# A change to a kernel

A Trainium2 kernel in Tile for eight cores. Each change is traced through the code before it is run; then its result is given, and at the end why.

## The inputs

From the reference program:

~~~python
kernel_name = 'mk_conv_preact_d1_conv_nchw512_2eafdf'
def setup_float32(seed: int = 0):
    np.random.seed(seed)
    _w = jnp.asarray
    def _rec_inputs():
        import jax
        import jax.numpy as jnp
        _gk = jax.random.key(0)
        x = -0.0002928 + 1 * jax.random.normal(jax.random.fold_in(_gk, 1), (8, 512, 32, 32), jnp.float32)
        return x
    x = _rec_inputs()
    def _L0_conv_setup():
        import jax, jax.numpy as jnp
        import numpy as np
        B, C1, C2, N, F, HEADS, E = (8, 512, 512, 2, 32, 4, 0.5)
        C = int(C2 * E)
        HD = C // HEADS
        BN_EPS = 0.001
        def conv2d(x, w, pad):
            return jax.lax.conv_general_dilated(x, w, (1, 1), [(pad, pad), (pad, pad)], dimension_numbers=('NCHW', 'OIHW', 'NCHW'))
        def bn_eval(x, p):
            g, b, m, v = p
            s = (g / jnp.sqrt(v + BN_EPS))[:, None, None]
            return (x - m[:, None, None]) * s + b[:, None, None]
        def cbs(x, w, p, pad):
            return jax.nn.silu(bn_eval(conv2d(x, w, pad), p))
        def bot_attention(x, qkv_w, rw, rh):
            b, c, h, w = x.shape
            hw = h * w
            qkv = conv2d(x, qkv_w, 0).reshape(b, 3, HEADS, HD, hw)
            q, k, v = (qkv[:, 0], qkv[:, 1], qkv[:, 2])
            r = (rw + rh).reshape(1, HEADS, HD, hw)
            logits = jnp.einsum('bhdi,bhdj->bhij', q, k + r) * HD ** (-0.5)
            a = jax.nn.softmax(logits, axis=-1)
            out = jnp.einsum('bhij,bhdj->bhdi', a, v)
            return out.reshape(b, c, h, w)
        key = jax.random.key(0)
        ks = iter(jax.random.split(key, 32))
        def nrm(shape, s=0.05):
            return jax.random.normal(next(ks), shape, jnp.float32) * s
        def bnp(cc):
            return jnp.stack([1.0 + 0.1 * jax.random.normal(next(ks), (cc,), jnp.float32), 0.1 * jax.random.normal(next(ks), (cc,), jnp.float32), 0.1 * jax.random.normal(next(ks), (cc,), jnp.float32), 0.5 + jax.random.uniform(next(ks), (cc,), jnp.float32)])
        return {'x': jax.random.normal(next(ks), (B, C1, F, F), jnp.float32), 'cv1_w': nrm((2 * C, C1, 1, 1)), 'cv1_bn': bnp(2 * C), 'cv2_w': nrm((C2, (2 + N) * C, 1, 1)), 'cv2_bn': bnp(C2), 'm_cv1_w': nrm((N, C, C, 3, 3)), 'm_cv1_bn': jnp.stack([bnp(C) for _ in range(N)]), 'm_qkv_w': nrm((N, 3 * C, C, 1, 1)), 'm_rw': jax.random.normal(next(ks), (N, 1, HEADS, HD, 1, F), jnp.float32), 'm_rh': jax.random.normal(next(ks), (N, 1, HEADS, HD, F, 1), jnp.float32), 'm_cv2_w': nrm((N, C, C, 1, 1)), 'm_cv2_bn': jnp.stack([bnp(C) for _ in range(N)])}
    _L0_conv_all = _L0_conv_setup()
    _L0_conv_in = {k: v for k, v in _L0_conv_all.items() if k in ('cv1_w', 'cv1_bn', 'cv2_w', 'cv2_bn', 'm_cv1_w', 'm_cv1_bn', 'm_qkv_w', 'm_rw', 'm_rh', 'm_cv2_w', 'm_cv2_bn', )}
    del _L0_conv_all
    return {
        "x": x,
        "L0_conv_cv1_w": _L0_conv_in["cv1_w"],
        "L0_conv_cv1_bn": _L0_conv_in["cv1_bn"],
        "L0_conv_cv2_w": _L0_conv_in["cv2_w"],
        "L0_conv_cv2_bn": _L0_conv_in["cv2_bn"],
        "L0_conv_m_cv1_w": _L0_conv_in["m_cv1_w"],
        "L0_conv_m_cv1_bn": _L0_conv_in["m_cv1_bn"],
        "L0_conv_m_qkv_w": _L0_conv_in["m_qkv_w"],
        "L0_conv_m_rw": _L0_conv_in["m_rw"],
        "L0_conv_m_rh": _L0_conv_in["m_rh"],
        "L0_conv_m_cv2_w": _L0_conv_in["m_cv2_w"],
        "L0_conv_m_cv2_bn": _L0_conv_in["m_cv2_bn"],
    }
def setup_inputs():
    return {k: jnp.asarray(v).astype(jnp.bfloat16) for k, v in setup_float32(0).items()}
~~~

## The kernel

This version passes the check below.

~~~python
from contextlib import ExitStack
import concourse.bass as bass
from concourse import mybir
from concourse.libnrt import PhysicalAddress
from concourse.masks import make_identity
from concourse.replica_groups import get_dma_mask_from_physical, logical_to_physical_core_id
BF = mybir.dt.bfloat16
F32 = mybir.dt.float32
ACT = mybir.ActivationFunctionType
ALU = mybir.AluOpType
ENG = mybir.EngineType
GROUPS = [list(range(8))]
def input_shard_spec():
    mesh = ("core_a", "core_b", "hbm")
    return {
        "x": (mesh, None, None, None),
        "L0_conv_m_cv1_w": ("core_a", "core_b", "hbm", None, None),
        "L0_conv_m_qkv_w": ("core_a", "core_b", "hbm", None, None),
        "L0_conv_m_cv2_w": ("core_a", "core_b", "hbm", None, None),
        "L0_conv_cv2_w": (("core_a", "core_b"), "hbm", None, None),
    }
def kernel(tc, ins, outs):
    with ExitStack() as es:
        K(tc, ins, outs[0], es).run()
class K:
    def __init__(self, tc, ins, out, es):
        self.tc, self.nc, self.ins, self.out, self.es = tc, tc.nc, ins, out, es
        pool = lambda name, bufs, **k: es.enter_context(tc.tile_pool(name=name, bufs=bufs, **k))
        self.cp = pool("cp", 1)
        self.pp = pool("pp", 2)
        PS = bass.MemoryType.PSUM
        self.psS = pool("psS", 2, space=PS)
        self.psA = pool("psA", 1, space=PS)
        self.psM = pool("psM", 3, space=PS)
        self.dr = pool("dr", 1, space=bass.MemoryType.DRAM)
    def pS(self, dt=F32, shape=(128, 2, 512)):
        return self.psS.tile(list(shape), dt, name="pS", tag="pS")
    def pA(self):
        return self.psA.tile([128, 4, 65], F32, name="pA", tag="pA")
    def pA_warm(self):
        return self.psA.tile([128, 512], F32, name="pA", tag="pA")
    def pM(self, dt=F32, shape=(128, 512)):
        return self.psM.tile(list(shape), dt, name="pM", tag="pM")
    def load(self):
        nc, cp, ins = self.nc, self.cp, self.ins
        self.x_sb = cp.tile([128, 4, 1024], BF, name="x_sb")
        xv = ins["x"][0].rearrange("(t p) h w -> p t (h w)", p=128)
        self.m1n = m1n = cp.tile([128, 1152], BF, name="m1n", tag="v", bufs=2)
        self.w1n = w1n = cp.tile([128, 4, 512], BF, name="w1n", tag="q", bufs=2)
        self.qkn = qkn = cp.tile([128, 3, 128], BF, name="qkn")
        self.m2n = m2n = cp.tile([128, 128], BF, name="m2n")
        self.c2n = c2n = cp.tile([128, 512], BF, name="c2n", tag="ship", bufs=2)
        self.bnn = bnn = cp.tile([64, 128], BF, name="bnn")
        self.rw = cp.tile([128, 2, 2, 32], BF, name="rw")
        self.rh = cp.tile([128, 2, 2, 32], BF, name="rh")
        nc.sync.dma_start(m1n[:], ins["L0_conv_m_cv1_w"][0].rearrange("o i a b -> o (i a b)"))
        for t in range(4):
            (nc.sync if t % 2 else nc.scalar).dma_start(self.x_sb[:, t], xv[:, t])
        nc.scalar.dma_start(w1n[:], ins["L0_conv_cv1_w"].rearrange("(t p) i a b -> p t (i a b)", p=128))
        nc.sync.dma_start(bnn[0:16], ins["L0_conv_cv1_bn"].rearrange("k (t p) -> (k t) p", p=128))
        nc.sync.dma_start(bnn[16:32], ins["L0_conv_cv2_bn"].rearrange("k (t p) -> (k t) p", p=128))
        nc.sync.dma_start(bnn[32:48], ins["L0_conv_m_cv1_bn"].rearrange("n k (t p) -> (n k t) p", p=128))
        nc.sync.dma_start(bnn[48:64], ins["L0_conv_m_cv2_bn"].rearrange("n k (t p) -> (n k t) p", p=128))
        nc.sync.dma_start(qkn[:], ins["L0_conv_m_qkv_w"][0].rearrange("(j o) i a b -> o j (i a b)", j=3))
        nc.sync.dma_start(m2n[:], ins["L0_conv_m_cv2_w"][0].rearrange("o i a b -> o (i a b)"))
        nc.sync.dma_start(c2n[:], ins["L0_conv_cv2_w"].rearrange("o i a b -> o (i a b)"))
        for n in range(2):
            nc.sync.dma_start(self.rw[:, n], ins["L0_conv_m_rw"][n].rearrange("z (t e) d a b -> (z e d) t (a b)", e=2))
            nc.sync.dma_start(self.rh[:, n], ins["L0_conv_m_rh"][n].rearrange("z (t e) d a b -> (z e d) t (a b)", e=2))
    def warm(self, n):
        for _ in range(n):
            self.nc.tensor.matmul(self.wps[:], self.wz[:, 0:128], self.wz[:], start=True, stop=True)
    def constants(self):
        nc, cp = self.nc, self.cp
        self.RC = cp.tile([128, 64], F32, name="RC")
        self.nrc = 0
        self.late = []
        self.step = 0
        self.ones = cp.tile([128, 16], BF, name="ones")
        nc.vector.memset(self.ones[:], 1.0)
        self.wz = cp.tile([128, 512], BF, name="wz", tag="z")
        nc.vector.memset(self.wz[:], 0.0)
        self.wps = self.pA_warm()
        self.ident = ident = cp.tile([128, 128], BF, name="ident")
        make_identity(nc, ident[:])
        self.gm = gm = cp.tile([128, 128], F32, name="gm", tag="ship", bufs=2)
        nc.gpsimd.memset(gm[:], 1.0 / 16.0)
        gm3 = gm[:].rearrange("p (a b) -> p a b", b=16)
        nc.gpsimd.affine_select(out=gm3, in_=gm3, compare_op=ALU.is_ge, fill=0.0, base=0,
                                pattern=[[-16, 8], [0, 16]], channel_multiplier=1)
        nc.gpsimd.affine_select(out=gm3, in_=gm3, compare_op=ALU.is_ge, fill=0.0, base=15,
                                pattern=[[16, 8], [0, 16]], channel_multiplier=-1)
        self.eps = cp.tile([128, 2], F32, name="eps")
        nc.vector.memset(self.eps[:, 0:1], 1e-5)
        nc.vector.memset(self.eps[:, 1:2], 1e-3)
        self.tiny = cp.tile([128, 1], F32, name="tiny")
        nc.scalar.activation(self.tiny[:], self.eps[:, 0:1], ACT.Sqrt)
        for y in self.yp:
            for r in (0, 33):
                nc.gpsimd.memset(y[:, :, r, :], 0.0)
                nc.gpsimd.memset(y[:, :, 1:33, r], 0.0)
        self.y0 = cp.tile([128, 2, 1024], BF, name="y0")
    def bn_transpose(self):
        self.pbn = self.pS(BF, (128, 64))
        self.nc.tensor.transpose(self.pbn[:], self.bnn[:], self.ident[0:64, 0:64])
    def bn_gather(self):
        nc, cp, pbn = self.nc, self.cp, self.pbn
        self.prm = prm = cp.tile([128, 4, 16], F32, name="prm")
        nc.vector.tensor_copy(prm[:, :, 0:8].rearrange("p k (a t) -> p a k t", a=2),
                              pbn[:, 0:32].rearrange("p (a k t) -> p a k t", a=2, k=4))
        for i in range(2):
            nc.vector.tensor_copy(prm[:, :, 8 + 4 * i:12 + 4 * i].rearrange("p k (n t) -> p n k t", n=2),
                                  pbn[:, 32 + 16 * i:48 + 16 * i].rearrange("p (n k t) -> p n k t", n=2, k=4))
        self.bnt = cp.tile([128, 16], F32, name="bntmp")
        nc.scalar.activation(self.bnt[:], prm[:, 3], ACT.Sqrt, bias=self.eps[:, 1:2])
    def bn_params(self):
        nc, cp = self.nc, self.cp
        g, b, m, v = (self.prm[:, k] for k in range(4))
        self.hs = hs = cp.tile([128, 16], F32, name="hs")
        self.hb = hb = cp.tile([128, 16], F32, name="hb")
        self.fs = fs = cp.tile([128, 16], F32, name="fs")
        self.fb = fb = cp.tile([128, 16], F32, name="fb")
        tmp = self.bnt
        nc.vector.reciprocal(tmp[:], tmp[:])
        nc.vector.tensor_tensor(fs[:], tmp[:], g, op=ALU.mult)
        nc.vector.tensor_tensor(tmp[:], fs[:], m, op=ALU.mult)
        nc.vector.tensor_tensor(fb[:], b, tmp[:], op=ALU.subtract)
        self.ns = ns = cp.tile([128, 16], F32, name="ns")
        nc.gpsimd.tensor_scalar(hs[:], fs[:], 0.5, 0.0, op0=ALU.mult, op1=ALU.add)
        nc.gpsimd.tensor_scalar(ns[:], fs[:], -0.5, 0.0, op0=ALU.mult, op1=ALU.add)
        nc.gpsimd.tensor_scalar(hb[:], fb[:], 0.5, 0.0, op0=ALU.mult, op1=ALU.add)
    def wino_weights(self):
        nc, pp = self.nc, self.pp
        w = self.m1n[:].rearrange("o (i a b) -> o b a i", a=3, b=3)
        t = pp.tile([128, 3, 128], F32, name="P", tag="P", bufs=5)
        self.u12 = u = pp.tile([128, 2, 3, 128], BF, name="P", tag="P", bufs=5)
        nc.gpsimd.tensor_tensor(t[:], w[:, 0], w[:, 2], op=ALU.add)
        nc.gpsimd.tensor_tensor(u[:, 0], t[:], w[:, 1], op=ALU.add)
        nc.gpsimd.tensor_tensor(u[:, 1], t[:], w[:, 1], op=ALU.subtract)
    def prep_weights(self, i):
        nc = self.nc
        if i == 0:
            w = self.m1n[:].rearrange("o (i a b) -> o b a i", a=3, b=3)
            blocks = [w[:, b, a] for b in (0, 2) for a in range(3)]
        elif i == 1:
            blocks = [self.u12[:, b, a] for b in range(2) for a in range(3)]
        else:
            blocks = [self.qkn[:, j] for j in range(3)] + [self.m2n[:]] + [self.c2n[:, 128 * k:128 * k + 128] for k in range(4)]
        nb = len(blocks)
        pw = self.pS(BF, (128, 16, 128))
        for b in range(nb):
            nc.tensor.transpose(pw[:, b], blocks[b], self.ident[:])
        if i == 1:
            nc.scalar.mul(self.mine[i], pw[:, 0:nb], 0.5)
        else:
            nc.scalar.copy(self.mine[i], pw[:, 0:nb])
    def send_weights(self, i):
        cc, every = self.cc, self.every
        inc = cc.remote_dma_broadcast_einops(every[i][:], self.mine[i].rearrange("p a b -> p (a b)"),
                                             remote_sem=cc.sems[i], repeat="R p f -> S p R f")
        return inc
    def w_conv(self, n, kt, j, dy, m):
        i, half = (0, j // 3) if j in (0, 3) else (1, j - 1)
        c = 128 * (3 * half + dy)
        return self.every[i][:, 4 * n + 2 * m + kt, c:c + 128]
    def w_qk(self, n, kt, j, m):
        ot = 2 * j + m
        return self.every[2][:, 4 * n + 2 * (ot // 3) + kt, 128 * (ot % 3):128 * (ot % 3) + 128]
    def w_v(self, n, kt):
        return self.every[2][:, 4 * n + 2 + kt, 128:384]
    def w_m2(self, n, kt, m):
        return self.every[2][:, 4 * n + 2 * m + kt, 384:512]
    def w_c2(self, kt, m):
        c = 512 + 128 * (kt % 4)
        return self.every[2][:, 2 * m + kt // 4, c:c + 128]
    def cv1_weights(self, kt):
        nc = self.nc
        pw = self.pM(BF, (128, 512))
        for ot in range(4):
            nc.tensor.transpose(pw[:, 128 * ot:128 * ot + 128], self.w1n[:, ot, 128 * kt:128 * kt + 128], self.ident[:])
        nc.scalar.copy(self.w1T[:, kt], pw[:])
    def gn_stats(self):
        nc, cp, x_sb = self.nc, self.cp, self.x_sb
        st = cp.tile([128, 3, 2, 6], F32, name="st")
        self.mv = mv = cp.tile([128, 4, 2], F32, name="mv")
        junk = cp.tile([128, 1024], BF, name="junk", tag="rr")
        self.sq = sq = cp.tile([128, 4], F32, name="sq")
        for t in (0, 1, 2):
            for h in range(2):
                nc.vector.bn_stats(st[:, t, h], x_sb[:, t, 512 * h:512 * h + 512])
            nc.vector.bn_aggr(mv[:, t], st[:, t].rearrange("p a b -> p (a b)"))
        nc.scalar.activation(junk[:], x_sb[:, 3], ACT.Identity, scale=1.0 / 1024, accum_out=mv[:, 3, 0:1])
        nc.scalar.activation(junk[:], x_sb[:, 3], ACT.Square, scale=1.0 / 32, accum_out=mv[:, 3, 1:2])
        nc.vector.tensor_mul(sq[:, 0:3], mv[:, 0:3, 0], mv[:, 0:3, 0])
        nc.vector.tensor_add(mv[:, 0:3, 1], mv[:, 0:3, 1], sq[:, 0:3])
    def gn_groups_mm(self):
        mv = self.mv
        self.pg = pg = self.pS(F32, (128, 4, 2))
        self.nc.tensor.matmul(pg[:].rearrange("p a b -> p (a b)"), self.gm[:], mv[:].rearrange("p a b -> p (a b)"), start=True, stop=True)
    def gn_groups(self):
        nc, cp = self.nc, self.cp
        sq, pg = self.sq, self.pg
        gst = cp.tile([128, 4, 2], F32, name="gst")
        self.gsc = gsc = cp.tile([128, 4], F32, name="gsc")
        self.gbi = gbi = cp.tile([128, 4], F32, name="gbi")
        nc.vector.tensor_copy(gst[:], pg[:])
        nc.vector.tensor_mul(sq[:], gst[:, :, 0], gst[:, :, 0])
        nc.vector.tensor_sub(gsc[:], gst[:, :, 1], sq[:])
        nc.scalar.activation(gsc[:], gsc[:], ACT.Sqrt, bias=self.eps[:, 0:1])
        self.bn_gather()
        nc.vector.reciprocal(gsc[:], gsc[:])
        nc.vector.scalar_tensor_tensor(gbi[:], gst[:, :, 0], -1.0, gsc[:], op0=ALU.mult, op1=ALU.mult)
    def gn_apply(self):
        nc = self.nc
        gsc, gbi = self.gsc, self.gbi
        self.xn = self.cp.tile([128, 4, 1024], BF, name="xn", tag="xn")
        for t in range(4):
            nc.vector.tensor_scalar(self.xn[:, t], self.x_sb[:, t], gsc[:, t:t + 1], gbi[:, t:t + 1], op0=ALU.mult, op1=ALU.add)
    def silu_act(self, dst, p, slot, key=None, folded=False):
        sc, bi = (2.0, 0.0) if folded else (self.fs[:, slot:slot + 1], self.fb[:, slot:slot + 1])
        self.nc.scalar.activation(dst, p, ACT.Silu, bias=bi, scale=sc)
    def silu(self, dst, p, slot, key=None, folded=False, slow=False):
        nc = self.nc
        n = 1
        for s in p.shape[1:]:
            n *= s
        self.flush(3)
        T = self.pp.tile([128, 512], F32, name="T", tag="T", bufs=5)
        v = lambda t: t[:, 0:n] if len(dst.shape) == 2 else t[:, 0:n].rearrange("p (r w) -> p r w", w=32)
        h = p
        if not folded:
            H = self.pp.tile([128, 512], F32, name="H", tag="H", bufs=4)
            nc.vector.tensor_scalar(H[:, 0:n], p, self.hs[:, slot:slot + 1], self.hb[:, slot:slot + 1], op0=ALU.mult, op1=ALU.add)
            h = v(H)
        stages = [lambda: nc.scalar.activation(T[:, 0:n], p if folded else H[:, 0:n], ACT.Tanh),
                  lambda: nc.vector.scalar_tensor_tensor(dst, v(T), 1.0, h, op0=ALU.add, op1=ALU.mult)]
        self.push(key, stages, slow)
    def silu2(self, dst, p, slot, extra, key=None, act=False, pool=False, part=None, slow=False):
        nc = self.nc
        Z = self.pp.tile([128, 2, 256], BF, name="Z", tag="Z", bufs=2)
        z = Z[:] if len(dst.shape) == 3 else Z[:].rearrange("p k (r w) -> p k r w", w=32)
        if act:
            for m in range(2):
                nc.scalar.activation(Z[:, m], p[:, m], ACT.Silu, bias=self.fb[:, slot + m:slot + m + 1], scale=self.fs[:, slot + m:slot + m + 1])
            nc.vector.tensor_tensor(dst, extra, z, op=ALU.add)
            return
        self.flush(3)
        T = self.pp.tile([128, 512], F32, name="T", tag="T", bufs=5)
        H = self.pp.tile([128, 512], F32, name="H", tag="H", bufs=4)
        for m in range(2):
            sc, bi = self.hs[:, slot + m:slot + m + 1], self.hb[:, slot + m:slot + m + 1]
            if part is None:
                nc.vector.tensor_scalar(H[:, 256 * m:256 * m + 256], p[:, m], sc, bi, op0=ALU.mult, op1=ALU.add)
            else:
                nc.vector.scalar_tensor_tensor(H[:, 256 * m:256 * m + 256], p[:, m], sc, part[:, m], op0=ALU.mult, op1=ALU.add)
        def finish():
            nc.vector.scalar_tensor_tensor(Z[:].rearrange("p k f -> p (k f)"), T[:], 1.0, H[:], op0=ALU.add, op1=ALU.mult)
            (nc.gpsimd if pool else nc.vector).tensor_tensor(dst, extra, z, op=ALU.add)
        self.push(key, [lambda: nc.scalar.activation(T[:], H[:], ACT.Tanh), finish], slow)
    def push(self, key, stages, slow):
        if not slow:
            stages.pop(0)()
        self.late.append((key, self.step, stages))
    def flush(self, keep=0):
        while len(self.late) > keep:
            for f in self.late.pop(0)[2]:
                f()
    def need(self, *keys):
        for x in self.late:
            if x[0] in keys:
                for f in x[2]:
                    f()
        self.late = [x for x in self.late if x[0] not in keys]
    def age(self):
        for x in self.late:
            if x[1] < self.step:
                x[2].pop(0)()
        self.late = [x for x in self.late if x[2]]
    def inner(self, i, k, r0, nr):
        return self.yp[i][:, k, 1 + r0:1 + r0 + nr, 1:33]
    def cv1(self, m, h):
        nc = self.nc
        p = self.pM()[:] if m < 2 or h else self.pS()[:, 0]
        for kt in range(4):
            nc.tensor.matmul(p, self.w1T[:, kt, 128 * m:128 * m + 128], self.xn[:, kt, 512 * h:512 * h + 512],
                             start=kt == 0, stop=kt == 3)
        if m < 2:
            self.silu(self.y0[:, m, 512 * h:512 * h + 512], p, m, key=f"c{h}", slow=True)
        else:
            self.silu_act(self.inner(0, m - 2, 16 * h, 16), p.rearrange("p (r w) -> p r w", w=32), m)
    def vtrans(self, n, r0, nr, kt=slice(0, 2), eng=("v", "v", "g", "g")):
        self.need(*(f"y{b}" for b in range(max(r0 - 1, 0) // 8, (r0 + nr - 2) // 8 + 1)))
        e = {"v": self.nc.vector, "g": self.nc.gpsimd}
        y = self.yp[n]
        d = [y[:, kt, r0:r0 + nr, k:k + 31:2] for k in range(4)]
        for g, j, x0, x1, op in zip(eng, (1, 2, 0, 3), (1, 2, 0, 1), (2, 1, 2, 3), (ALU.add,) + (ALU.subtract,) * 3):
            e[g].tensor_tensor(self.V[:, kt, j, r0:r0 + nr], d[x0], d[x1], op=op)
    def conv_half(self, c, pair):
        nc, pp = self.nc, self.pp
        n, m, r0, nr, silu = c["arg"]
        k = 16 * nr
        slot = 8 + 2 * n + m
        sc, nsc, bi = (t[:, slot:slot + 1] for t in (self.hs, self.ns, self.hb))
        p = c[pair] = self.pM()[:]
        for half, j in enumerate(pair):
            i = 0
            for kt in range(2):
                for dy in range(3):
                    nc.tensor.matmul(p[:, half * k:half * k + k], self.w_conv(n, kt, j, dy, m), self.V[:, kt, j, dy + r0:dy + r0 + nr],
                                     start=i == 0, stop=i == 5)
                    i += 1
        if pair == (1, 2):
            C = pp.tile([128, 256], F32, name="C", tag="C")
            T = c["T"] = pp.tile([128, 512], F32, name="T", tag="T", bufs=5)
            ev, od = (T[:, 0:2 * k].rearrange("p (a b) -> p b a", b=2)[:, i] for i in range(2))
            nc.vector.tensor_scalar(C[:, 0:k], p[:, 0:k], sc, bi, op0=ALU.mult, op1=ALU.add)
            nc.vector.scalar_tensor_tensor(ev, p[:, k:2 * k], sc, C[:, 0:k], op0=ALU.mult, op1=ALU.add)
            nc.vector.scalar_tensor_tensor(od, p[:, k:2 * k], nsc, C[:, 0:k], op0=ALU.mult, op1=ALU.add)
        if len(c) == 4:
            T, p = c["T"], c[0, 3]
            ev, od = (T[:, 0:2 * k].rearrange("p (a b) -> p b a", b=2)[:, i] for i in range(2))
            nc.vector.scalar_tensor_tensor(ev, p[:, 0:k], sc, ev, op0=ALU.mult, op1=ALU.add)
            nc.vector.scalar_tensor_tensor(od, p[:, k:2 * k], nsc, od, op0=ALU.mult, op1=ALU.add)
            silu(self.z[:, m, 32 * r0:32 * (r0 + nr)], T[:, 0:2 * k], slot, key="z", folded=True)
    def conv(self, n, m, r0, nr, silu):
        c = {"arg": (n, m, r0, nr, silu)}
        self.conv_half(c, (1, 2))
        self.conv_half(c, (0, 3))
    def new_z(self):
        self.z = self.cp.tile([128, 2, 1024], BF, name="z", tag="z")
    def new_part(self):
        self.part = self.cp.tile([128, 4, 4, 256], BF, name="part", tag="xn")
    def layer_tiles(self, n):
        cp, nc = self.cp, self.nc
        self.q = cp.tile([128, 2, 1024], BF, name="q", tag="q", bufs=2)
        self.kr = cp.tile([128, 2, 1024], BF, name="kr", tag="kr", bufs=2)
        self.v = cp.tile([128, 8, 4, 65], BF, name="v", tag="v", bufs=2)
        self.rr = cp.tile([128, 2, 32, 32], BF, name="rr", tag="rr")
        nc.gpsimd.memset(self.v[:, :, :, 64:65], 1.0)
        for k in range(2):
            nc.gpsimd.tensor_tensor(self.rr[:, k], self.rw[:, n, k].unsqueeze(1).to_broadcast([128, 32, 32]),
                                    self.rh[:, n, k].unsqueeze(2).to_broadcast([128, 32, 32]), op=ALU.add)
    def qk(self, n, h, j, m, act=False):
        self.need("z")
        nc = self.nc
        if n == 1 and self.new:
            (self.q, self.kr, self.v), self.new = self.new, None
        hs = slice(512 * h, 512 * h + 512)
        p = self.pM()
        for kt in range(2):
            nc.tensor.matmul(p[:], self.w_qk(n, kt, j, m), self.z[:, kt, hs], start=kt == 0, stop=kt == 1)
        if j == 1:
            nc.vector.tensor_tensor(self.kr[:, m, hs], p[:], self.rr[:, m].rearrange("p a b -> p (a b)")[:, hs], op=ALU.add)
        elif act:
            nc.scalar.copy(self.q[:, m, hs], p[:])
        else:
            nc.vector.tensor_copy(self.q[:, m, hs], p[:])
    def vproj(self, n, h, jg, act=False):
        self.need("z")
        nc = self.nc
        p = self.pM(F32, (128, 2, 256))
        j0 = 4 * h + 2 * jg
        for jj in range(2):
            for kt in range(2):
                nc.tensor.matmul(p[:, jj], self.z[:, kt, 128 * (j0 + jj):128 * (j0 + jj) + 128], self.w_v(n, kt),
                                 start=kt == 0, stop=kt == 1)
        (nc.scalar.copy if act else nc.vector.tensor_copy)(self.v[:, j0:j0 + 2, :, 0:64], p[:].rearrange("p a (h d) -> p a h d", d=64))
    def S(self, b, hp, u):
        nc = self.nc
        s = self.pS()
        for w in range(2):
            jt = 2 * u + w
            for e in range(2):
                nc.tensor.matmul(s[:, e, 256 * w:256 * w + 256], self.kr[64 * e:64 * e + 64, hp, 128 * jt:128 * jt + 128],
                                 self.q[64 * e:64 * e + 64, hp, 256 * b:256 * b + 256], start=True, stop=True)
        key = (b, hp, u // 2)
        if u % 2 == 0:
            self.P[key] = self.pp.tile([128, 2, 2, 512], BF, name="P", tag="P", bufs=5)
        nc.scalar.activation(self.P[key][:, u % 2], s[:], ACT.Exp, scale=0.125)
    def AV(self, b, hp, u):
        nc = self.nc
        if u == 0:
            self.a = self.pA()
        a, P = self.a, self.P[(b, hp, u // 2)]
        for w in range(2):
            jt = 2 * u + w
            for e in range(2):
                for it in range(2):
                    g, c = 2 * e + it, 256 * w + 128 * it
                    nc.tensor.matmul(a[:, g], P[:, u % 2, e, c:c + 128], self.v[:, jt, 2 * hp + e],
                                     start=jt == 0 and g == 0, stop=jt == 7 and g == 3)
        if u == 3:
            if hp == 0:
                self.P[(b,)] = self.pp.tile([128, 2, 256], BF, name="o", tag="o")
            rc = self.RC[:, self.nrc:self.nrc + 4]
            self.nrc += 4
            nc.vector.reciprocal(rc, a[:, :, 64])
            ov = self.P[(b,)][:, :, 128 * hp:128 * hp + 128].rearrange("p t (e d) -> p e t d", d=64)
            av = a[:, :, 0:64].rearrange("p (e t) d -> p e t d", e=2)
            rv = rc.rearrange("p (e t) -> p e t", e=2).unsqueeze(3).to_broadcast([128, 2, 2, 64])
            nc.vector.tensor_tensor(ov, av, rv, op=ALU.mult)
    def proj_t(self, b, act=False):
        nc = self.nc
        c0, nn = self.blocks[b]
        o = self.P[(b,)]
        ao = self.P[(b,)] = self.pp.tile([128, 2, 256], BF, name="a", tag="a")
        pt = self.pM(BF, (128, 2, 256))
        for ct in range(2):
            for it in range(nn // 128):
                nc.tensor.transpose(pt[:, ct, 128 * it:128 * it + 128], o[:, it, 128 * ct:128 * ct + 128], self.ident[:])
        (nc.scalar.copy if act else nc.vector.tensor_copy)(ao[:], pt[:])
    def proj_m(self, n, b, last=False, pool=False):
        nc = self.nc
        c0, nn = self.blocks[b]
        r0, nr = c0 // 32, nn // 32
        if n == 1 and b == 0:
            self.y3 = self.cp.tile([128, 2, 1024], BF, name="y3", tag="z")
        p = self.pM(F32, (128, 2, 256))
        for m in range(2):
            for kt in range(2):
                nc.tensor.matmul(p[:, m], self.w_m2(n, kt, m), self.P[(b,)][:, kt, 0:nn], start=kt == 0, stop=kt == 1)
        dst = self.yp[1][:, :, 1 + r0:1 + r0 + nr, 1:33] if n == 0 else self.y3[:, :, c0:c0 + nn].rearrange("p k (r w) -> p k r w", w=32)
        self.silu2(dst, p, 12 + 2 * n, self.yp[n][:, :, 1 + r0:1 + r0 + nr, 1:33], key=f"w{b}" if n else f"y{b}", act=last, pool=pool)
    def cv2_rhs(self, kt, c0, nn):
        if kt < 2:
            return self.y0[:, kt, c0:c0 + nn]
        if kt < 6:
            return self.inner((kt - 2) // 2, kt % 2, c0 // 32, nn // 32)
        return self.y3[:, kt - 6, c0:c0 + nn]
    def cv2_part(self, b, k):
        self.need(f"c{b // 2}", f"y{b}")
        nc = self.nc
        c0, nn = self.blocks[b]
        p = self.pM(F32, (128, 2, 256))
        for m in range(2):
            for kt in range(6):
                nc.tensor.matmul(p[:, m], self.w_c2(kt, 2 * k + m), self.cv2_rhs(kt, c0, nn), start=kt == 0, stop=kt == 5)
        if b == 3:
            nc.vector.tensor_copy(self.part[:, b, 2 * k:2 * k + 2], p[:])
            return
        for m in range(2):
            slot = 4 + 2 * k + m
            nc.vector.tensor_scalar(self.part[:, b, 2 * k + m], p[:, m], self.hs[:, slot:slot + 1], self.hb[:, slot:slot + 1],
                                    op0=ALU.mult, op1=ALU.add)
    def cv2(self, b, k, act=False, part=False, pool=True):
        self.need(f"c{b // 2}", f"y{b}", f"w{b}")
        nc = self.nc
        if k == 0:
            self.ship_sb[b] = self.cp.tile([128, 4, 256], BF, name="ship", tag="ship", bufs=2)
        c0, nn = self.blocks[b]
        p = self.pM(F32, (128, 2, 256))
        raw = part and b == 3
        if raw:
            nc.tensor.matmul(p[:].rearrange("p k f -> p (k f)"), self.ident[:], self.part[:, b, 2 * k:2 * k + 2].rearrange("p k f -> p (k f)"),
                             start=True, stop=False)
        for m in range(2):
            for kt in range(6 if part else 0, 8):
                nc.tensor.matmul(p[:, m], self.w_c2(kt, 2 * k + m), self.cv2_rhs(kt, c0, nn), start=kt == (6 if part and not raw else 0), stop=kt == 7 and (m == 1 or not raw))
        self.silu2(self.ship_sb[b][:, 2 * k:2 * k + 2], p, 4 + 2 * k, self.x_sb[:, 2 * k:2 * k + 2, c0:c0 + nn], key=f"out{b}{k}", act=act, pool=pool, slow=pool and b > 0,
                   part=self.part[:, b, 2 * k:2 * k + 2] if part and not raw else None)
    def ship(self, b, m0, m1, sem):
        self.need(*(f"out{b}{k}" for k in range(m0 // 2, m1 // 2)))
        tc, nc, cc = self.tc, self.nc, self.cc
        c0, nn = self.blocks[b]
        phys = logical_to_physical_core_id
        total = sum(get_dma_mask_from_physical(phys(r), phys(0)).bit_count() for r in range(1, 8))
        ov = self.out.rearrange("r (t p) h w -> p r t (h w)", p=128)
        gat = self.gat[b]
        f0, f1 = m0 * nn, m1 * nn
        sb = self.ship_sb[b]
        for arm in tc.SwitchCoreId([ENG.Pool, ENG.SP], n=128):
            r = arm.logical % 8
            if r:
                tgt = phys(arm.logical - r)
                pa = PhysicalAddress.from_phys(tgt, node_id=arm.pa.node_id)
                cc.remote_dma(gat[r - 1][:, f0:f1] if b < 1 else gat[:, r - 1, f0:f1], sb[:, m0:m1].rearrange("p t f -> p (t f)"), remote_sem=sem, pid=pa.pnc, routing_id=pa.rid,
                              dma_engine_mask=get_dma_mask_from_physical(arm.pa.phys, tgt))
            else:
                cols = slice(c0, c0 + nn)
                nc.sync.dma_start(ov[:, 0, m0:m1, cols], sb[:, m0:m1])
                gv = gat[:].rearrange("r p f -> p r f") if b < 1 else gat[:]
                cc.wait_inc(sem, total, acquire=[gat[:, :, f0:f1]])
                for m in range(m0, m1):
                    nc.sync.dma_start(ov[:, 1:8, m, cols], gv[:, :, m * nn:m * nn + nn])
    def run(self):
        tc, nc, cp = self.tc, self.nc, self.cp
        self.every = [cp.tile([128, 8, n * 128], BF, name=f"every{i}") for i, n in enumerate((6, 6, 8))]
        self.V = cp.tile([128, 2, 4, 34, 16], BF, name="V")
        mine = cp.tile([128, 20, 128], BF, name="mine", tag="kr", bufs=2)
        self.mine = [mine[:, 0:6], mine[:, 6:12], mine[:, 12:20]]
        self.flags = cp.tile([16, 8, 1], F32, name="flags")
        self.gat = [self.dr.tile([7, 128, 1024], BF, name=f"gat{b}") for b in range(1)] + [cp.tile([128, 7, 1024], BF, name=f"gat{b}") for b in range(1, 4)]
        self.blocks = [(256 * b, 256) for b in range(4)]
        self.yp = [cp.tile([128, 2, 34, 34], BF, name=f"yp{i}") for i in range(2)]
        order = {ENG.Pool, ENG.SP, ENG.PE}
        with ExitStack() as es:
            with tc.manual_schedule(engines=order | {ENG.Activation, ENG.DVE}):
                self.load()
                self.cc = es.enter_context(tc.collective(
                    replica_groups=GROUPS, sems=10,
                    shared_outs=[e[:] for e in self.every] + [g[:] for g in self.gat] + [self.flags[:]]))
                self.start()
            with tc.manual_schedule(engines=order | {ENG.Activation, ENG.DVE}):
                self.run_layers()
        unsafe = self.nc.values_load(self.any_flag[0:1, 0:1])
        with tc.If(unsafe != 0):
            with tc.collective(replica_groups=GROUPS, sems=5, shared_outs=[g[:] for g in self.gat]) as self.cc:
                self.redo()
    def start(self):
        nc, cc = self.nc, self.cc
        self.constants()
        self.w1T = self.cp.tile([128, 4, 512], BF, name="w1T", tag="v", bufs=2)
        self.warm(7)
        self.wino_weights()
        self.prep_weights(0)
        incs = [self.send_weights(0)]
        self.gn_stats()
        self.warm(5)
        self.prep_weights(1)
        self.gn_groups_mm()
        incs.append(self.send_weights(1))
        self.bn_transpose()
        self.gn_groups()
        for kt in range(4):
            self.cv1_weights(kt)
        nc.scalar.activation(self.tiny[:], self.bnt[:, 0:1], ACT.Silu)
        self.gn_apply()
        self.warm(3)
        self.bn_params()
        for m in (2, 3):
            for h in range(2):
                self.cv1(m, h)
                kt = slice(m - 2, m - 1)
                if h == 0:
                    self.vtrans(0, 0, 17, kt, "vvvg")
                else:
                    self.vtrans(0, 17, 17, kt, "vvgg" if m == 2 else "vvvg")
        self.prep_weights(2)
        incs.append(self.send_weights(2))
        self.layer_tiles(0)
        for i in range(3):
            cc.wait_inc(cc.sems[i], incs[i], acquire=[self.every[i][:]])
    def check_sums(self):
        nc, cp, cc = self.nc, self.cp, self.cc
        assert self.nrc == 64
        ok = cp.tile([128, 64], F32, name="ok")
        okm = cp.tile([128, 1], BF, name="okm")
        nc.vector.tensor_scalar(ok[:], self.RC[:], 1e-30, 1.0, op0=ALU.is_ge, op1=ALU.mult)
        nc.vector.scalar_tensor_tensor(ok[:], self.RC[:], 1e30, ok[:], op0=ALU.is_le, op1=ALU.mult)
        nc.vector.tensor_reduce(okm[:], ok[:], op=ALU.min, axis=mybir.AxisListType.X)
        p = self.pS(F32, (16, 1))
        nc.tensor.matmul(p[:], self.ones[:], okm[:], start=True, stop=True)
        flag = cp.tile([16, 1], F32, name="flag")
        nc.vector.tensor_scalar(flag[:], p[:], 127.5, 1.0, op0=ALU.is_lt, op1=ALU.mult)
        inc = cc.remote_dma_broadcast_einops(self.flags[:], flag[:], remote_sem=cc.sems[8], repeat="R p f -> S p R f")
        cc.wait_inc(cc.sems[8], inc, acquire=[self.flags[:]])
        self.any_flag = cp.tile([16, 1], mybir.dt.int32, name="any_flag")
        nc.vector.tensor_reduce(self.any_flag[:], self.flags[:, :, 0], op=ALU.max, axis=mybir.AxisListType.X)
    def attend_max(self, b):
        nc, pp = self.nc, self.pp
        c0, nn = self.blocks[b]
        o = self.P[(b,)] = pp.tile([128, nn // 128, 256], BF, name="o", tag="o")
        for h in range(4):
            hp, e = h // 2, h % 2
            rows = slice(64 * e, 64 * e + 64)
            for it in range(nn // 128):
                s = self.pS()
                for j in range(2):
                    nc.tensor.matmul(s[:, j], self.q[rows, hp, c0 + 128 * it:c0 + 128 * it + 128],
                                     self.kr[rows, hp, 512 * j:512 * j + 512], start=True, stop=True)
                mx = pp.tile([128, 1], F32, name="mx", tag="mx")
                sm = pp.tile([128, 1], F32, name="sm", tag="sm")
                nc.vector.tensor_reduce(mx[:], s[:].rearrange("p a b -> p (a b)"), op=ALU.max, axis=mybir.AxisListType.X)
                nc.vector.tensor_scalar(mx[:], mx[:], -0.125, 0.0, op0=ALU.mult, op1=ALU.add)
                w = pp.tile([128, 1024], BF, name="P", tag="P", bufs=5)
                wt = pp.tile([128, 8, 128], BF, name="P", tag="P", bufs=5)
                nc.scalar.activation(w[:], s[:].rearrange("p a b -> p (a b)"), ACT.Exp, bias=mx[:], scale=0.125, accum_out=sm[:])
                pt = self.pM(BF, (128, 8, 128))
                for jt in range(8):
                    nc.tensor.transpose(pt[:, jt], w[:, 128 * jt:128 * jt + 128], self.ident[:])
                nc.vector.tensor_copy(wt[:], pt[:])
                a = self.pA()
                for jt in range(8):
                    nc.tensor.matmul(a[:, 0, 0:64], wt[:, jt], self.v[:, jt, h, 0:64], start=jt == 0, stop=jt == 7)
                nc.vector.reciprocal(sm[:], sm[:])
                nc.vector.tensor_scalar(o[:, it, 64 * h:64 * h + 64], a[:, 0, 0:64], sm[:], 0.0, op0=ALU.mult, op1=ALU.add)
    def redo(self):
        self.cc.wait_entry_barrier(synchronizes=[g[:] for g in self.gat])
        for n in range(2):
            self.layer_tiles(n)
            self.P = {}
            self.new_z()
            self.vtrans(n, 0, 34)
            for m in range(2):
                for r0 in (0, 16):
                    self.conv(n, m, r0, 16, self.silu)
            for h in range(2):
                for m in range(2):
                    self.qk(n, h, 0, m)
                    self.qk(n, h, 1, m)
                    self.vproj(n, h, m)
            for b in range(4):
                self.attend_max(b)
                self.proj_t(b)
                self.proj_m(n, b)
        for b in range(4):
            for k in range(2):
                self.cv2(b, k)
            self.ship(b, 0, 4, self.cc.sems[b])
    ORDER = [(b, hp, w) for w in (0, 2) for b in (0, 1) for hp in (0, 1)] + [(b, hp, w) for b in (2, 3) for hp in (0, 1) for w in (0, 2)]
    AVS = {4: [(0, 0, 0)], 5: [(0, 0, 2), (0, 1, 0)], 6: [(0, 1, 2), (1, 0, 0)], 7: [(1, 0, 2), (1, 1, 0)], 8: [(1, 1, 2)]}
    AVS.update({9 + i: [(2 + i // 4, i // 2 % 2, 2 * (i % 2))] for i in range(8)})
    def steps(self, i0, i1, fill):
        for i in range(i0, i1):
            self.step += 1
            avs = list(self.AVS.get(i, ()))
            todo = list(fill.get(i, ())) + ["a"] * 2
            if "S0" not in todo:
                todo[0:0] = ["S0", "S1"]
            for f in todo:
                if f in ("S0", "S1"):
                    if i < 16:
                        b, hp, u = self.ORDER[i]
                        self.S(b, hp, u + (f == "S1"))
                    if f == "S1":
                        self.age()
                elif f != "a":
                    f()
                elif avs:
                    b, hp, u = avs.pop(0)
                    self.AV(b, hp, u)
                    self.AV(b, hp, u + 1)
    def next_layer(self, n):
        old = self.q, self.kr, self.v
        self.layer_tiles(n)
        self.new = self.q, self.kr, self.v
        self.q, self.kr, self.v = old
    def run_layers(self):
        cc, cp = self.cc, self.cp
        L = lambda f, *a, **k: (lambda: f(*a, **k))
        QK, VP, T, M = (lambda *a, f=f, **k: L(f, *a, **k) for f in (self.qk, self.vproj, self.proj_t, self.proj_m))
        CV1, PART, CV2, VT = (lambda *a, f=f, **k: L(f, *a, **k) for f in (self.cv1, self.cv2_part, self.cv2, self.vtrans))
        SHIP = lambda b: L(self.ship, b, 0, 4, cc.sems[3 + b])
        HALF = lambda k: L(self.ship, 2, 2 * k, 2 * k + 2, cc.sems[(5, 9)[k]])
        def XY(n, m, r0, nr):
            c = {"arg": (n, m, r0, nr, self.silu)}
            return L(self.conv_half, c, (1, 2)), L(self.conv_half, c, (0, 3))
        self.new_z()
        self.P = {}
        self.conv(0, 0, 0, 16, self.silu_act)
        self.conv(0, 1, 0, 16, self.silu_act)
        X0, Y0 = XY(0, 0, 16, 16)
        X1, Y1 = XY(0, 1, 16, 16)
        U0, W0 = XY(1, 0, 0, 15)
        U1, W1 = XY(1, 1, 0, 15)
        E0, F0 = XY(1, 0, 15, 8)
        E1, F1 = XY(1, 1, 15, 8)
        X0()
        self.qk(0, 0, 1, 0)
        self.qk(0, 0, 0, 0, act=True)
        a, s0, s1 = "a", "S0", "S1"
        self.steps(0, 17, {
            0: [QK(0, 0, 1, 1), QK(0, 0, 0, 1), Y0],
            1: [X1, VP(0, 0, 0)],
            2: [Y1],
            3: [CV1(0, 0), VP(0, 0, 1), QK(0, 1, 1, 0), QK(0, 1, 1, 1)],
            4: [a, VP(0, 1, 0), VP(0, 1, 1), QK(0, 1, 0, 0)],
            5: [a, QK(0, 1, 0, 1), a],
            6: [a, CV1(1, 0), T(0), a],
            7: [a, M(0, 0), a],
            8: [a, CV1(0, 1), T(1)],
            9: [s0, M(0, 1), s1, a, CV1(1, 1)],
            10: [VT(1, 0, 17, eng="vvgg"), a, L(self.next_layer, 1), self.new_part, PART(0, 0), self.new_z, U0],
            11: [a, W0],
            12: [a, U1, T(2, act=True)],
            13: [s0, M(0, 2), s1, a, W1, VT(1, 17, 8, eng="vvgg")],
            14: [a, PART(0, 1), E0],
            15: [F0, a, E1, F1],
            16: [a, PART(2, 0), T(3), QK(1, 0, 1, 0), QK(1, 0, 0, 0, act=True)]})
        self.ship_sb = {}
        old, self.P = self.P, {}
        def last_proj():
            new, self.P = self.P, old
            self.proj_m(0, 3)
            self.P = new
        X0, Y0 = XY(1, 0, 23, 9)
        X1, Y1 = XY(1, 1, 23, 9)
        self.steps(0, 17, {
            0: [QK(1, 0, 1, 1), QK(1, 0, 0, 1, act=True), last_proj, VP(1, 0, 0)],
            1: [VT(1, 25, 9, eng="vvgg"), VP(1, 0, 1), PART(2, 1)],
            2: [X0, Y0, X1, Y1],
            3: [PART(3, 0), QK(1, 1, 1, 0), QK(1, 1, 1, 1)],
            4: [a, VP(1, 1, 0), VP(1, 1, 1), QK(1, 1, 0, 0)],
            5: [a, QK(1, 1, 0, 1), a],
            6: [a, PART(3, 1), a, T(0)],
            7: [a, M(1, 0), a],
            8: [a, T(1), CV2(0, 0, part=True)],
            9: [M(1, 1), a, CV2(0, 1, part=True)],
            10: [a, PART(1, 0)],
            11: [SHIP(0), a, CV2(1, 0, part=True)],
            12: [a, CV2(1, 1), T(2, act=True)],
            13: [SHIP(1), s0, M(1, 2), s1, a],
            14: [a, CV2(2, 0, part=True, pool=False)],
            15: [CV2(2, 1, part=True, pool=False), s0, s1, HALF(0), a, HALF(1)],
            16: [a, T(3)]})
        self.proj_m(1, 3, last=True)
        for k in range(2):
            self.cv2(3, k, act=True, part=True, pool=False)
            self.ship(3, 2 * k, 2 * k + 2, cc.sems[6 + k])
        self.check_sums()
~~~

## The check

Each version is built for the chip and then run in the instruction-level simulator with its race detector on. The run must end, and the outputs must be finite and agree with the reference within bounds. A version can fail by a data race, a semaphore race, a deadlock, NaN or inf, wrong values, a read of memory that it has not written, or a refusal by the build. The simulator fills memory that was never written with NaN and refuses most reads of bytes that still belong to an earlier tile. Tile gives a tile its slot at its first write; tiles of one tag take their slots in the order in which the code first writes them, while other ready work may be reordered; a deadlock over slots is found when the kernel is built.

## Change 1, to the kernel above

~~~diff
--- before.py
+++ after.py
@@ -458,7 +458,8 @@
                 nc.tensor.matmul(p[:, m], self.w_c2(kt, 2 * k + m), self.cv2_rhs(kt, c0, nn), start=kt == (6 if part and not raw else 0), stop=kt == 7 and (m == 1 or not raw))
         self.silu2(self.ship_sb[b][:, 2 * k:2 * k + 2], p, 4 + 2 * k, self.x_sb[:, 2 * k:2 * k + 2, c0:c0 + nn], key=f"out{b}{k}", act=act, pool=pool, slow=pool and b > 0,
                    part=self.part[:, b, 2 * k:2 * k + 2] if part and not raw else None)
-    def ship(self, b, m0, m1, sem):
+    held = []
+    def ship(self, b, m0, m1, sem, hold=False):
         self.need(*(f"out{b}{k}" for k in range(m0 // 2, m1 // 2)))
         tc, nc, cc = self.tc, self.nc, self.cc
         c0, nn = self.blocks[b]
@@ -478,10 +479,15 @@
             else:
                 cols = slice(c0, c0 + nn)
                 nc.sync.dma_start(ov[:, 0, m0:m1, cols], sb[:, m0:m1])
+                parts = self.held + [(m0, m1, sem)]
+                self.held = parts if hold else []
+                if hold:
+                    continue
                 gv = gat[:].rearrange("r p f -> p r f") if b < 1 else gat[:]
-                cc.wait_inc(sem, total, acquire=[gat[:, :, f0:f1]])
-                for m in range(m0, m1):
-                    nc.sync.dma_start(ov[:, 1:8, m, cols], gv[:, :, m * nn:m * nn + nn])
+                for h0, h1, hsem in parts:
+                    cc.wait_inc(hsem, total, acquire=[gat[:, :, h0 * nn:h1 * nn]])
+                    for m in range(h0, h1):
+                        nc.sync.dma_start(ov[:, 1:8, m, cols], gv[:, :, m * nn:m * nn + nn])
     def run(self):
         tc, nc, cp = self.tc, self.nc, self.cp
         self.every = [cp.tile([128, 8, n * 128], BF, name=f"every{i}") for i, n in enumerate((6, 6, 8))]
@@ -706,5 +712,5 @@
         self.proj_m(1, 3, last=True)
         for k in range(2):
             self.cv2(3, k, act=True, part=True, pool=False)
-            self.ship(3, 2 * k, 2 * k + 2, cc.sems[6 + k])
+            self.ship(3, 2 * k, 2 * k + 2, cc.sems[6 + k], hold=k == 0)
         self.check_sums()
~~~

### Trace

1. The diff, in order.
 - Hunk 1 adds a class attribute `held = []` and a keyword `hold=False` on `ship`.
 - Hunk 2 changes the `else` (receiving) arm. After the local store `nc.sync.dma_start(ov[:, 0, m0:m1, cols], sb[:, m0:m1])`, a Python list `parts` is built from `self.held` and `(m0, m1, sem)`. `self.held` is then rewritten. With `hold` the arm ends by `continue`; otherwise each entry of `parts` gets a `cc.wait_inc` and stores from `gat`.
 - Hunk 3 passes `hold=k == 0` in the last loop, so block 3, columns 0:512 of `gat[3]`, semaphore `cc.sems[6]`, is deferred to the call with `cc.sems[7]`.
 - No tile, pool tag, PSUM bank or shape is added.

2. Is the class attribute shared in a harmful way? `self.held + [...]` makes a new list and `self.held = ...` binds it on the instance, so the class list is never mutated. `redo` calls `self.ship(b, 0, 4, self.cc.sems[b])` after `check_sums`; with an empty `held` there its `parts` would be its own entry. That much is harmless.

3. The calls without `hold` in `run_layers`: `SHIP(0)`, `SHIP(1)`, `HALF(0)`, `HALF(1)`. Each finds `held` empty, gives `parts = [(m0, m1, sem)]`, and sets `held` to `[]`. For `HALF(1)`: b=2, m0=2, m1=4, nn=256, acquire columns 512:1024, semaphore `cc.sems[9]`; the stores read `gv[:, :, 512:768]` and `768:1024`. These match the old lines, since `f0, f1 = m0 * nn, m1 * nn`. Nothing changes for blocks 0 to 2.

4. Are the slices right for the held entry, taken as a single one? In the second block 3 call `h0, h1 = 0, 2`, nn=256, so the acquire covers `gat[:, :, 0:512]`. The `m` loop stores columns 0:256 and 256:512 into `ov[:, 1:8, 0]` and `ov[:, 1:8, 1]`. Both halves belong to b=3, so `gat`, `gv`, `cols` and `total` are the same objects or values in both calls. The senders write `gat[:, r - 1, f0:f1]` with f0:f1 = 0:512 on sem 6, then 512:1024 on sem 7. One entry per half would therefore be sound, and the read would sit behind its wait.

5. How often does the `else` body run in one call of `ship`? The enclosing line is `for arm in tc.SwitchCoreId([ENG.Pool, ENG.SP], n=128)`, with `r = arm.logical % 8` and `tgt = phys(arm.logical - r)`. The modulus and the subtraction only make sense if `arm.logical` goes past 7: the code is traced for 128 logical ids, eight per chip, sixteen chips. The body is Python that runs once per arm at build time, while the device takes one arm at run time. The receiving branch is thus traced for logical 0, 8, 16, ..., 120, which is 16 times per call. The statements on `self.held` are Python state and are not per arm.

6. The first block 3 call by hand, `hold=True`, m0=0, m1=2, sem=`cc.sems[6]`, arms taken in rising order.
 - Arm 0: `held` is `[]`, `parts` has 1 entry, `self.held = parts`, `continue`.
 - Arms 1 to 7: r is not 0, so a `remote_dma` is traced and `held` is untouched.
 - Arm 8: `parts = self.held + [(0, 2, sems[6])]` has 2 entries.
 - Arm 64, a middle one and the ninth receiving arm: 9 entries.
 - Arm 120, the last receiving arm: 16 entries.

 Nothing resets `held` between arms. The call leaves 16 copies of `(0, 2, sems[6])`.

7. The second block 3 call, `hold=False`, m0=2, m1=4, sem=`cc.sems[7]`.
 - Arm 0: `parts` is 16 copies of `(0, 2, sems[6])` plus `(2, 4, sems[7])`, 17 entries. Then `self.held = parts if hold else []` empties it.
 - Arm 8: `parts` is only `(2, 4, sems[7])`. The same holds for 16 to 120.

 So the arm of logical 0 carries 16 waits on `cc.sems[6]`, each for `total`. The receiving arms of the other fifteen chips carry none, and would never store the first half of block 3 from `gat`.

8. Can the 16 waits be met? `total` is the sum over r = 1..7 of the mask bit counts towards core 0, which is everything the seven senders add to `cc.sems[6]` in the first call. Each sender's arm traces one `remote_dma` with `remote_sem=sem` per call, and no other line uses `cc.sems[6]`: the others are 0 to 2, `sems[3 + b]` for b = 0 and 1, (5, 9), 7 and 8. The semaphore therefore receives `total` once.

 `wait_inc(sem, inc)` is used throughout with the increment that the sends of one call contribute, so it waits for a further increase by that amount. The first wait passes and the stores go out. The second needs 2·`total`, the sixteenth 16·`total`. Whether the wait is kept as a running threshold or consumes the count, the second one has no increments left to meet it.

9. Would duplicates be harmless if `wait_inc` meant an absolute threshold? Then arm 0 would repeat the same stores of the same bytes 16 times and end with the right values. The method's body is not printed. Its name, and the use of one call's increment as its argument, speak for the relative meaning.

10. What stops next on core 0? The wait sits in an arm on Pool and SP, after which `check_sums` sends and awaits flags with `cc.sems[8]`. Core 0 would not get past its second wait on `cc.sems[6]`; the other seven cores wait for its flag in `cc.wait_inc(cc.sems[8], inc, ...)`. No later instruction on any core increments `cc.sems[6]`, so nothing frees it.

11. Weighing. The slices, the semaphore per half and the deferral itself close. The build-time list shared across the traced arms does not: 16 held entries land in the first receiving arm, the one the eight simulated cores use. The certain consequence under a relative wait is a core that waits for increments nobody sends, met before any value is compared. The missing first half in arms 8 to 120 concerns chips that an eight-core run would not select. The remaining doubt is whether the switch traces fewer arms, or the wait is absolute. The forecast is a hang.

Verdict before the run: it deadlocks (chance of passing: 14 in 100).

### Result

The version deadlocked.

~~~text
concourse.bass_interp.DeadlockException: Deadlock detected!
 Core 0 deadlocked waiting for Sem97 (barrier_Pool_Activation_PE_DVE_SP_release), sem=0 is_ge 1 in instruction I-20673
 Core 0 deadlocked waiting for Sem97 (barrier_Pool_Activation_PE_DVE_SP_release), sem=0 is_ge 1 in instruction I-20675
~~~

## Trying a fix

Steps 6 to 8 found it: arm 0 announces `cc.sems[6]` 16 times, so its stores need up to 16·`total` where senders give one. Core 0's engines behind Sem97, 0 against 1, likely await the engine holding those stores. The list must change once per call, not per arm.

~~~diff
--- before.py
+++ after.py
@@ -470,4 +470,6 @@
         f0, f1 = m0 * nn, m1 * nn
         sb = self.ship_sb[b]
+        parts = self.held + [(m0, m1, sem)]
+        self.held = parts if hold else []
         for arm in tc.SwitchCoreId([ENG.Pool, ENG.SP], n=128):
             r = arm.logical % 8
@@ -480,6 +482,4 @@
                 cols = slice(c0, c0 + nn)
                 nc.sync.dma_start(ov[:, 0, m0:m1, cols], sb[:, m0:m1])
-                parts = self.held + [(m0, m1, sem)]
-                self.held = parts if hold else []
                 if hold:
                     continue
~~~

Each receiving arm of the second block 3 call now gets exactly two entries, `cc.sems[6]` and `cc.sems[7]`, each announced once for `total`, which the seven senders supply. All other calls keep one entry. No tile or semaphore is added. The new risk is that the first half's increments are announced only in a later switch, so they may land before the announcement; nothing else counts on that semaphore, so the count should hold. Chance of passing: 86 in 100.

The patched version passed the check.

The run confirms that every count declared on the paths it takes can now be met and that rewriting the list in each arm was the fault; the patched version was not run on a chip. The patch cures the fault, adds no order beyond the change's own and gives up none of the deferral. Which engine was held behind the barrier stays likely only, a reading that the pass does not test.

## Why change 1 failed

The rule: `cc.wait_inc`, as called in this kernel, only declares a coming count, and this core's later reads and writes of the acquired buffer wait for it; declarations on one semaphore add up. Python state rewritten inside `for arm in tc.SwitchCoreId([ENG.Pool, ENG.SP], n=128)` changes once per traced arm, so what one arm declares depends on the arms traced before it. The rule comes from the code and from how `cc.wait_inc` counts.

Before the change each receiving arm declared only its own call's `(sem, total)`, with no state carried between arms or calls. A chip would likely hang too: by the code the counts never arrive (not run).

The trace in hindsight. Steps 5 to 8 decided it. The result fits the relative reading in step 9, which had rested on a method body that is not printed: the counts add up.

Step 10 is false in "The wait sits in an arm on Pool and SP": `cc.wait_inc` executes nothing there, and the SP stores that read `gat` wait. Its "the other seven cores wait for its flag" was a guess; the message names only core 0.

Step 11 is loose in "the one the eight simulated cores use": of the eight only core 0 takes that arm, the other seven send.

The second fault, the first half missing in arms 8 to 120, is absent from the patched version, whose receiving arms each hold both entries; an eight-core run tests only arm 0 of them.

To carry over. When a change keeps Python state across calls, check whether the statement that updates it lies inside a loop over arms such as `tc.SwitchCoreId`, and count how often it is traced in one call. Then compare the declared semaphore total of each arm with what the senders add.
